# A change to a kernel

A Trainium2 kernel in raw Bass. Each change is traced through the code before it is run; then its result is given, and at the end why.

## The inputs

The reference program's inputs, by name, type and shape:

~~~text
x: float32 [128, 64, 384]
adj: float32 [128, 64, 64]
L0_gnn_Wl: float32 [2, 384, 384]
L0_gnn_bl: float32 [2, 384]
L0_gnn_Ws: float32 [2, 384, 384]
L0_gnn_bs: float32 [2, 384]
L0_gnn_Wr: float32 [2, 384, 384]
L0_gnn_br: float32 [2, 384]
L0_gnn_ln_w: float32 [2, 384]
L0_gnn_ln_b: float32 [2, 384]
L1_gnn_W_left: float32 [384, 384]
L1_gnn_b_left: float32 [384]
L1_gnn_W_self: float32 [384, 384]
L1_gnn_b_self: float32 [384]
L1_gnn_W_right: float32 [384, 384]
L1_gnn_b_right: float32 [384]
L1_gnn_gamma: float32 [384]
L1_gnn_beta: float32 [384]
~~~

## The kernel

This version passes the check below. Parts that the changes do not touch are left out, as marked.

~~~python
import concourse.bass as bass
from concourse import mybir
from contextlib import ExitStack
F32 = mybir.dt.float32
F32R = mybir.dt.float32r
ALU = mybir.AluOpType
ACT = mybir.ActivationFunctionType
AX = mybir.AxisListType
P = 128
NODES = 64
D = 384
CH = D // P
DX = D + 2
TILES = 64
PAIRS = TILES // 2
PHASES = 3
STEPS = PHASES * PAIRS
# ... lines 18 to 23 left out
LEFT, RIGHT, SELF = 0, 1, 2
ROW_GAMMA, ROW_BETA, ROW_LEFT, ROW_RIGHT, ROW_SELF = range(5)
PIECES = 3 * CH
Q = 32
QUARTERS = P // Q
# ... lines 29 to 31 left out
class Step:
    def __init__(self, phase, half, parity):
        self.half, self.parity = half, parity
        self.n = 2 * half + parity
        self.phase = self.n // PAIRS if isinstance(half, int) else phase
        self.g = self.n - PAIRS * self.phase
        self.bounded = self.phase != 1
        self.normal = self.n - (PAIRS if self.phase == 2 else 0)
    def before_bounded(self):
        return self.normal if self.bounded else PAIRS
    def ahead(self, k):
        parity = self.parity + k
        return Step(self.phase, self.half + parity // 2, parity % 2)
    def level(self):
        return self.phase > 0 and self.ahead(1).exists()
    def exists(self):
        return not isinstance(self.n, int) or 0 <= self.n < STEPS
    def tile(self, k):
        return 2 * self.n + k
    def slot(self, k):
# ... lines 52 to 58 stand in the diff
    return s.n if s.phase == 0 else s.n - PAIRS + FIRST_BY_BLOCKS
def at_least(eng, sem, value):
    if not isinstance(value, int) or value > 0:
        eng.wait_ge(sem, value)
PIECES_IN = {3 + 2 * i: 1 for i in range(PIECES)}
WRITTEN = 12
BIAS_IN = {21: RIGHT, 22: LEFT, 23: SELF}
def pieces_of(s):
    if not isinstance(s.n, int) or s.phase + 1 == PHASES or s.g not in PIECES_IN:
        return []
    first = sum(count for g, count in PIECES_IN.items() if g < s.g)
    return [(s.phase + 1, first + i) for i in range(PIECES_IN[s.g])]
def bias_of(s):
    if not isinstance(s.n, int) or s.phase + 1 == PHASES or s.g not in BIAS_IN:
        return None
    return BIAS_IN[s.g]
def walk(eng, body):
    for phase in range(PHASES):
        first, last = phase * PAIRS // 2, (phase + 1) * PAIRS // 2 - 1
        written = WRITTEN if phase + 1 < PHASES else 1
        for half in range(first, first + written):
            body(Step(phase, half, 0))
            body(Step(phase, half, 1))
        with eng.Fori(first + written, last - 1) as half:
            body(Step(phase, half, 0))
            body(Step(phase, half, 1))
        for half in (last - 1, last):
            body(Step(phase, half, 0))
            body(Step(phase, half, 1))
def adj_gnn_program(nc, x, adj, weights, vectors, identity, triangles, out):
    x_pairs = x.rearrange("(g k p) d -> g p k d", k=2, p=P)
    out_pairs = out.rearrange("(g k p) d -> g p k d", k=2, p=P)
    squares = nc.dram_tensor("squares", (2, P, QUARTERS, RUN), F32, kind="Internal").ap()
    ctx = ExitStack()
    with ctx:
# ... lines 94 to 106 left out
        turned = sb("turned", [P, QUARTERS, RUN])
# ... lines 108 to 157 left out
        source_blocks = nodes[:, :].rearrange("p (n q y) -> p q n y", q=QUARTERS, y=Q)
        moved = nodes[:, :].rearrange("p (a e) -> p a e", a=QUARTERS)
        moved_rows = nodes[:, :].rearrange("p (a n r) -> p n a r", a=QUARTERS, r=Q)
# ... lines 161 to 199 left out
        cross_turned = sem("cross_turned")
        blocks_moved = sem("blocks_moved")
        blocks_turned = sem("blocks_turned")
        cross_added = sem("cross_added")
# ... lines 204 to 216 left out
        blocks_placed = sem("blocks_placed")
# ... lines 218 to 232 left out
        rstd_done = sem("rstd_done")
# ... lines 234 to 236 left out
        def vector_row(phase, v, extra=0):
# ... lines 238 to 244 left out
        def _(sp):
            def load_x(s):
                at_least(sp, in_stats_done, 2 * s.n - 2)
                sp.dma_start(rows[:, bass.ds(2 * s.g, 2), :],
                             x_pairs[bass.ds(s.g, 1)].rearrange("g p k d -> p (g k) d")).then_inc(x_in[s.parity], 16)
            def load_residual(s):
                at_least(sp, post_done, s.tile(0) - 2)
                sp.dma_start(rows[:, bass.ds(2 * s.g, 2), :],
                             x_pairs[bass.ds(s.g, 1)].rearrange("g p k d -> p (g k) d")).then_inc(residual_in[s.parity], 16)
            def load_adj(s):
                at_least(sp, edge_done, s.n)
                sp.dma_start(adj_in[:, :, :], adj[:, bass.ds(2 * s.g, 2), :]).then_inc(adj_arrived, 16)
            def load_piece(phase, i):
                n = (phase - 1) * PIECES + i
                at_least(sp, piece_lo, n - 1)
                sp.dma_start(piece[:, n % 2], weights[phase, i]).then_inc(piece_in[n % 2], 16)
            def load_bias_rows(phase):
                if phase > 1:
                    for side in (LEFT, RIGHT):
                        sp.wait_ge(side_seeded[side], 2 * PAIRS * (phase - 1))
                    sp.wait_ge(self_seeded, 2 * PAIRS * (phase - 1))
                sp.dma_start(vector_rows[:, phase % 2, ROW_LEFT * D:(ROW_SELF + 1) * D].rearrange("p (v d) -> p v d", d=D),
                             vectors[phase, ROW_LEFT:ROW_SELF + 1].partition_broadcast(P)).then_inc(bias_rows_in[phase % 2], 16)
            def load_norm_rows(phase):
                if phase > 1:
                    sp.wait_ge(post_done, 2 * PAIRS * (phase - 1))
                sp.dma_start(vector_rows[:, phase % 2, ROW_GAMMA * D:(ROW_BETA + 1) * D].rearrange("p (v d) -> p v d", d=D),
                             vectors[phase, ROW_GAMMA:ROW_BETA + 1].partition_broadcast(P)).then_inc(norm_rows_in[phase % 2], 16)
            def store(s):
                at_least(sp, post_done, s.tile(2))
                sp.dma_start(out_pairs[bass.ds(s.g, 1)].rearrange("g p k d -> p (g k) d"), rows[:, bass.ds(2 * s.g, 2), :])\
                  .then_inc(out_written[s.parity], 16)
            def write_squares(s):
                sp.dma_start(squares[s.parity], turned[:, :, :]).then_inc(squares_out, 16)
            def read_squares(s):
                for q in range(QUARTERS):
                    sp.dma_start(moved[q * Q:(q + 1) * Q], squares[s.parity].rearrange("(a y) q e -> q y a e", y=Q)[q])\
                      .then_inc(nodes_in, 16)
# ... lines 283 to 289 stand in the diff
                for phase, i in pieces_of(s):
                    load_piece(phase, i)
                if s.phase == 1:
                    load_residual(s)
                if isinstance(s.n, int) and s.g == 8 and s.phase + 1 < PHASES:
                    load_bias_rows(s.phase + 1)
                if isinstance(s.n, int) and s.g == PAIRS - 3 and s.phase + 1 < PHASES:
                    load_norm_rows(s.phase + 1)
# ... lines 298 to 316 left out
            load_first(RIGHT, (0,), first_chunk_in)
            load_first_bias(RIGHT)
            load_first(RIGHT, (1, 2), first_in[RIGHT])
            load_first_bias(LEFT)
            load_first(LEFT, (0, 1, 2), first_in[LEFT])
            load_x(Step(0, 0, 1))
            load_first(SELF, (0, 1, 2), first_in[SELF])
            load_first_bias(SELF)
# ... lines 325 to 334 stand in the diff
            final = Step(2, STEPS // 2 - 1, 1)
            for k in range(2):
                sp.wait_ge(post_done, final.tile(k) + 1)
                sp.dma_start(out_pairs[final.g, :, k], rows[:, 2 * final.g + k]).then_inc(out_written[final.parity], 16)
            sp.wait_ge(out_written[0], 16 * PAIRS // 2)
            sp.wait_ge(out_written[1], 16 * (PAIRS // 2 + 1))
        @block.tensor
        def _(pe):
            def transpose_first(s, k):
                at_least(pe, score_summed, 2 * s.n)
                at_least(pe, cross_added, s.n)
# ... lines 346 to 349 left out
            def scores(s):
                pe.wait_ge(node_hi, s.n + 1)
                pe.wait_ge(node_lo, s.n + 1)
                at_least(pe, score_summed, 2 * s.n)
# ... lines 354 to 359 left out
            def turn_cross(s):
                pe.wait_ge(cross_packed, 4 * (s.n + 1))
                at_least(pe, cross_added, s.n)
                nc.tensor.matmul(edge_bank[:, 3 * P:4 * P], cross_pack, ident_r[:, :],
                                 start=True, stop=True, skip_group_check=True).then_inc(cross_turned, 1)
            def spread_max(s):
                pe.wait_ge(max_placed, s.n + 1 - PAIRS)
# ... lines 367 to 378 left out
            def weights_split(s, k, w, c):
                if isinstance(s.n, int) and s.g == 0 and k == 0:
# ... lines 381 to 384 left out
            def project_side(s, k, side, within=None):
                if isinstance(s.n, int) and (s.n, k, side) == (0, 0, RIGHT):
                    pe.wait_ge(first_split, 1)
                else:
                    pe.wait_ge(node_hi, s.n + 1)
                    pe.wait_ge(node_lo, s.n + 1)
                pe.wait_ge(side_seeded[side], s.tile(k) + 1)
                project(s, k, side, side_bank[side][k], side_product[side], within=within)
            def project_self(s, k, within=None):
                pe.wait_ge(self_seeded, s.tile(k) + 1)
                project(s, k, SELF, context_bank[k], self_product, within=within)
            def weigh(s, k):
# ... lines 397 to 399 left out
                for side in (RIGHT, LEFT):
                    pe.wait_ge(side_hi[side], s.tile(k) + 1)
                    pe.wait_ge(side_lo[side], s.tile(k) + 1)
                    for a, b in PASSES:
                        mm = nc.tensor.matmul(context_bank[k][:, 0:DX], attn_t[:, a, k, 1 - side], side_parts[:, side, b],
                                              start=False, stop=(side == LEFT and a == LO), skip_group_check=True)
                mm.then_inc(context_product, 1)
            def first_steps():
                s0, s1, s2, s3, s4, s5 = (Step(0, 0, 0).ahead(i) for i in range(6))
                scores(s0)
                project_side(s0, 0, RIGHT)
# ... lines 411 to 426 stand in the diff
                project_side(s1, 1, RIGHT)
                scores(s2)
                weigh(s1, 0)
                project_self(s1, 1)
                turn_cross(s2)
            def body(s):
                if isinstance(s.n, int) and s.n < 2:
                    return
                prev, nxt = s.ahead(-1), s.ahead(1)
                project_side(s, 0, RIGHT)
                if prev.exists():
                    weigh(prev, 1)
                project_side(s, 0, LEFT)
# ... lines 440 to 442 left out
                project_side(s, 1, RIGHT)
                if nxt.exists() and not by_blocks(nxt):
                    turn_cross(nxt)
                weigh(s, 0)
                project_side(s, 1, LEFT, within=(lambda: spread_max(nxt)) if nxt.exists() and not nxt.bounded else None)
# ... lines 448 to 455 left out
            for k in range(2):
                open_bank(side_bank[RIGHT][k])
                open_bank(side_bank[LEFT][k])
# ... lines 459 to 462 left out
            for k in range(2):
                transpose_first(Step(0, 0, 0), k)
# ... lines 465 to 467 left out
            weigh(Step(2, STEPS // 2 - 1, 1), 1)
        @block.scalar
        def _(act):
            def fill_source(s, k):
                if isinstance(s.n, int) and s.n in (1, 2):
                    act.wait_ge(first_moved, 2 * s.n)
                elif isinstance(s.n, int) and s.n == 3:
                    act.wait_ge(nodes_turned, 1)
                elif not isinstance(s.n, int) or s.n > 3:
# ... lines 477 to 483 left out
            def split_nodes(s):
                act.wait_ge(nodes_in, 16 * QUARTERS * (s.n - 1))
                nc.scalar.activation(node_rows(s, HI), moved_rows, ACT.Copy).then_inc(node_hi, 1)
            def split_first_nodes(s, k):
                act.wait_ge(first_moved, s.tile(k) + 1)
                nc.scalar.activation(node_t[:, s.parity, k, :, HI], first_bank[k][:, 0:D].rearrange("p (c r) -> p c r", c=CH), ACT.Copy)\
                  .then_inc(first_rounded if k == 0 else node_hi, 1)
            def copy_cross(s):
                act.wait_ge(scored, s.n + 1)
                at_least(act, score_summed, 2 * s.n)
                if by_blocks(s):
                    act.wait_ge(cross_added, s.n)
                    for copied in (cross_flat, cross_diagonal):
                        for half in HALVES:
                            nc.scalar.activation(copied[half], scores4[half, :, 1, half], ACT.Copy).then_inc(cross_packed, 1)
                    return
                if s.phase == 1:
                    act.wait_ge(cross_added, s.n)
                else:
                    at_least(act, cross_turned, s.n)
                for h, half in enumerate(HALVES):
                    nc.scalar.activation(cross_here[h], scores4[half, :, 1, half], ACT.Copy).then_inc(cross_packed, 1)
                for h, half in enumerate(HALVES):
                    nc.scalar.activation(cross_blocks[HALVES[1 - h], 1 + h], scores4[half, 1 - h, 1, half], ACT.Copy).then_inc(cross_packed, 1)
            def totals(s):
                act.wait_ge(max_bias_done, s.n + 1 - PAIRS)
                act.wait_ge(den_done, s.tile(0) - 2)
                for k in range(2):
                    nc.scalar.activation(score_copy[:, k], score[:, k], ACT.Exp, bias=max_bias[:, k:k + 1], scale=SCALE,
                                         accum_out=total[:, s.parity, k:k + 1]).then_inc(total_done, 1)
            def exponentials(s):
                if not s.bounded:
                    act.wait_ge(shift_done, s.n + 1 - PAIRS)
                    nc.scalar.activation(score[:, :, :], score[:, :, :], ACT.Exp, scale=SCALE).then_inc(exp_done, 2)
                    return
                act.wait_ge(cross_added, s.n + 1)
                at_least(act, den_done, s.tile(0) - 2)
                for k in range(2):
                    nc.scalar.activation(score[:, k], score[:, k], ACT.Exp, scale=SCALE,
                                         accum_out=total[:, s.parity, k:k + 1]).then_inc(exp_done, 1)
            def split_edges(s):
                act.wait_ge(blocks_placed, s.n + 1)
                at_least(act, context_product, s.tile(0))
                nc.scalar.activation(attn_t[:, HI].rearrange("p k u r -> p (k u r)"), edge_block[:, :, :, :].rearrange("p k u r -> p (k u r)"),
                                     ACT.Copy).then_inc(attn_hi, 1)
            def bias_row_here(s, k, w):
                if isinstance(s.n, int) and s.g == 0 and k == 0:
# ... lines 531 to 534 left out
            def seed_side(s, k, side):
                bias_row_here(s, k, side)
                at_least(act, side_lo[side], s.tile(k) - 1)
                nc.scalar.activation(side_bank[side][k][:, 0:D], vector_row(s.phase, ROW_LEFT + side), ACT.Copy)\
                  .then_inc(side_seeded[side], 1)
            def split_side(s, k, side):
                act.wait_ge(side_product[side], s.tile(k) + 1)
                at_least(act, context_product, s.tile(k))
                nc.scalar.activation(side_parts[:, side, HI, 0:D], side_bank[side][k][:, 0:D], ACT.Copy).then_inc(side_hi[side], 1)
            def seed_self(s, k):
                bias_row_here(s, k, SELF)
                prev = s.ahead(-1)
                if prev.exists() and prev.level():
                    act.wait_ge(squared, prev.tile(k) + 1 - 2 * PAIRS)
                else:
                    at_least(act, centred, s.tile(k) - 1)
                nc.scalar.activation(context_bank[k][:, 0:DX], vector_row(s.phase, ROW_SELF, 2), ACT.Copy)\
                  .then_inc(self_seeded, 1)
            def scale_self(s, k):
                act.wait_ge(self_product, s.tile(k) + 1)
                act.wait_ge(diag_done, s.n + 1)
                nc.scalar.activation(context_bank[k][:, 0:DX], context_bank[k][:, 0:DX], ACT.Identity,
                                     scale=diag[:, s.parity, k:k + 1]).then_inc(self_scaled, 1)
# ... lines 558 to 567 left out
            def level_bias(phase, w):
                n = 3 * (phase - 1) + list(BIAS_IN.values()).index(w)
                act.wait_ge(bias_rows_in[phase % 2], 16)
                at_least(act, piece_lo, phase * PIECES)
# ... lines 572 to 581 left out
            def split_first(w, i):
                act.wait_ge(first_chunk_in if (w, i) == (RIGHT, 0) else first_in[w], 16)
                nc.scalar.activation(piece_part(0, w * CH + i, HI), first_raw[:, w * CH + i], ACT.Copy).then_inc(first_hi[w], 1)
            def first_steps():
                s0, s1, s2, s3, s4, s5 = (Step(0, 0, 0).ahead(i) for i in range(6))
                fill_source(s0, 0)
                fill_source(s0, 1)
                split_first(RIGHT, 0)
                split_first_nodes(s0, 0)
# ... lines 591 to 646 stand in the diff
                if isinstance(s.n, int) and s.n < 2:
                    return
                prev, nxt, third = s.ahead(-1), s.ahead(1), s.ahead(3)
                pieces, averaged = pieces_of(s), pieces_of(s.ahead(-1))
                if nxt.exists():
                    split_nodes(nxt)
                if prev.exists() and prev.level():
                    square(prev, 0)
                seed_side(s, 1, RIGHT)
                split_side(s, 0, RIGHT)
                seed_self(s, 0)
# ... lines 658 to 660 left out
                if s.bounded:
                    split_edges(s)
                split_side(s, 0, LEFT)
                if not s.bounded:
                    split_edges(s)
                scale_self(s, 0)
                if nxt.exists():
                    copy_cross(nxt)
                seed_side(s, 1, LEFT)
# ... lines 670 to 677 left out
                split_side(s, 1, RIGHT)
                seed_self(s, 1)
                if nxt.exists() and nxt.bounded:
                    exponentials(nxt)
                if nxt.exists() and not nxt.bounded:
                    totals(nxt)
                if nxt.exists():
                    seed_side(nxt, 0, RIGHT)
                split_side(s, 1, LEFT)
                if nxt.exists() and not nxt.bounded:
                    exponentials(nxt)
                if nxt.exists():
                    seed_side(nxt, 0, LEFT)
                scale_self(s, 1)
# ... lines 692 to 696 left out
        def _(dve):
            def input_stats(s, k):
                if isinstance(s.n, int) and (s.n, k) == (0, 0):
# ... lines 700 to 702 left out
                at_least(dve, in_rstd_done, s.normal)
                nc.vector.bn_stats(in_stats[:, k], rows[:, s.slot(k)]).then_inc(in_stats_raw, 1)
            def gather_input(s, k):
                dve.wait_ge(in_stats_raw, 2 * s.normal + k + 1)
                nc.vector.memset(gate[:, k:k + 1], 0.0)
                nc.vector.bn_aggr(in_moments[:, k], in_stats[:, k]).then_inc(in_stats_done, 1)
            def input_shift(s):
                dve.wait_ge(in_rstd_done, s.normal + 1)
                at_least(dve, source_ready, s.tile(0))
                nc.vector.scalar_tensor_tensor(in_shift[:, :], in_moments[:, :, 0], -1.0, in_rstd[:, :],
                                               ALU.mult, ALU.mult).then_inc(in_shift_done, 1)
            def turn_nodes(s):
                dve.wait_ge(source_ready, s.tile(2))
                at_least(dve, squares_out, 16 * (s.n - 2))
                nc.vector.transpose(turned[:, :, :], source_blocks).then_inc(nodes_turned, 1)
# ... lines 718 to 720 left out
            def split_first_nodes(s, k):
                if k == 0:
                    dve.wait_ge(first_rounded, s.n + 1)
                else:
                    dve.wait_ge(node_hi, s.n + 1)
                nc.vector.tensor_tensor(node_t[:, s.parity, k, :, LO],
                                        first_bank[k][:, 0:D].rearrange("p (c r) -> p c r", c=CH),
                                        node_t[:, s.parity, k, :, HI].bitcast(F32), ALU.subtract).then_inc(first_split if k == 0 else node_lo, 1)
            def sum_scores(s):
                dve.wait_ge(cross_packed, 4 * (s.n + 1))
                for h, half in enumerate(HALVES):
                    copied = cross_flat[half] if by_blocks(s) else cross_here[h]
                    nc.vector.tensor_tensor(score[half], scores4[half, :, 0, half], copied.bitcast(F32),
                                            ALU.add).then_inc(score_summed, 1)
            def turn_blocks(s):
                dve.wait_ge(blocks_moved, QUARTERS * (block_index(s) + 1))
                nc.vector.transpose(turned_blocks, cross[:, 1].bitcast(F32)).then_inc(blocks_turned, 1)
            def add_cross(s):
                dve.wait_ge(score_summed, 2 * s.n + 2)
                if by_blocks(s):
                    dve.wait_ge(blocks_turned, block_index(s) + 1)
                    nc.vector.tensor_tensor(score[:, :, :], score[:, :, :], own_edge[:, :, :], ALU.add).then_inc(cross_added, 1)
                    return
                dve.wait_ge(cross_turned, turn_index(s) + 1)
                nc.vector.tensor_tensor(score[:, :, :], score[:, :, :], turned_cross, ALU.add).then_inc(cross_added, 1)
            def row_maximum(s):
                dve.wait_ge(cross_added, s.n + 1)
                nc.vector.tensor_reduce(row_max[:, :], score[:, :, :], op=ALU.max, axis=AX.X).then_inc(max_done, 1)
            def place_max(s):
                dve.wait_ge(max_done, s.n + 1 - PAIRS)
# ... lines 751 to 754 left out
            def shift_scores(s):
                dve.wait_ge(max_spread, s.n + 1 - PAIRS)
                dve.wait_ge(total_done, 2 * (s.n + 1 - PAIRS))
                nc.vector.tensor_tensor(score[:, :, :], score[:, :, :], max_rows, ALU.subtract).then_inc(shift_done, 1)
            def mask_edges(s):
                dve.wait_ge(exp_done, 2 * s.n + 2)
                dve.wait_ge(adj_arrived, 16 * (s.n + 1))
                at_least(dve, blocks_placed, s.n)
                at_least(dve, own_done, s.n)
                nc.vector.tensor_tensor(edge[:, :, :], score[:, :, :], adj_in[:, :, :], ALU.mult).then_inc(edge_done, 1)
            def denominator(s, k):
                dve.wait_ge(context_product, s.tile(k) + 1)
                dve.wait_ge(exp_done, 2 * s.n + 2)
                at_least(dve, den_sq_done, s.n)
                nc.vector.scalar_tensor_tensor(den[:, k:k + 1], total[:, s.parity, k:k + 1], GUARD, context_bank[k][:, D:D + 1],
                                               ALU.mult, ALU.add).then_inc(den_done, 1)
            def diagonal(s):
                dve.wait_ge(own_done, s.n + 1)
                nc.vector.tensor_reduce(diag[:, s.parity], own_edge[:, :, :], op=ALU.add, axis=AX.X).then_inc(diag_done, 1)
            def squared_denominator(s):
                dve.wait_ge(den_done, s.tile(2))
                at_least(dve, spread_done, s.n)
                nc.vector.tensor_tensor(den_sq[:, :], den[:, :], den[:, :], ALU.mult).then_inc(den_sq_done, 1)
# ... lines 778 to 790 left out
            def split_first(w, i):
                dve.wait_ge(first_hi[w], i + 1)
                nc.vector.tensor_tensor(piece_part(0, w * CH + i, LO), first_raw[:, w * CH + i],
                                        piece_part(0, w * CH + i, HI).bitcast(F32), ALU.subtract).then_inc(first_lo[w], 1)
            def split_edges(s):
                dve.wait_ge(attn_hi, s.n + 1)
                nc.vector.tensor_tensor(attn_t[:, LO].rearrange("p k u r -> p (k u r)"),
                                        edge_block[:, :, :, :].rearrange("p k u r -> p (k u r)"),
                                        attn_t[:, HI].rearrange("p k u r -> p (k u r)").bitcast(F32),
                                        ALU.subtract).then_inc(attn_lo, 1)
            def split_side(s, k, side):
                dve.wait_ge(side_hi[side], s.tile(k) + 1)
                nc.vector.tensor_tensor(side_parts[:, side, LO, 0:D], side_bank[side][k][:, 0:D],
                                        side_parts[:, side, HI, 0:D].bitcast(F32), ALU.subtract).then_inc(side_lo[side], 1)
# ... lines 805 to 807 left out
            def by_stats(s, k):
                return s.tile(k) if s.phase == 0 else 2 * PAIRS + k
# ... lines 810 to 813 left out
            def spreads(s):
                if s.level():
                    dve.wait_ge(squared, s.tile(2) - 2 * PAIRS)
                else:
                    dve.wait_ge(moments_done, s.tile(2))
                dve.wait_ge(den_sq_done, s.n + 1)
                nc.vector.scalar_tensor_tensor(spread[:, :], den_sq[:, :], GNN_EPS, moments[:, :, 1],
                                               ALU.mult, ALU.add).then_inc(spread_done, 1)
            def centre(s, k):
                if isinstance(s.n, int) and s.g == 0:
                    dve.wait_ge(norm_rows_in[s.phase % 2], 16 * (s.phase // 2 + 1))
                at_least(dve, post_done, s.tile(k) - 1)
# ... lines 826 to 834 left out
            def norm(s, k):
                dve.wait_ge(rstd_done, s.n + 1 if s.ahead(1).exists() else s.n + k + 1)
                dve.wait_ge(centred, s.tile(k) + 1)
                to, done = (rows[:, s.slot(k)], post_done) if s.phase == 0 else (context[:, k:k + 1], normed)
                nc.vector.scalar_tensor_tensor(to, context[:, k:k + 1], rstd[:, k:k + 1],
                                               vector_row(s.phase, ROW_BETA).unsqueeze(1),
                                               ALU.mult, ALU.add).then_inc(done, 1)
            def residual(s, k):
                dve.wait_ge(normed, s.tile(k) + 1 - 2 * PAIRS)
                if s.phase == 1:
                    dve.wait_ge(residual_in[s.parity], 16 * (s.half + 1 - PAIRS // 2))
                nc.vector.scalar_tensor_tensor(rows[:, s.slot(k)], context[:, k:k + 1], 0.0, rows[:, s.slot(k)], ALU.max, ALU.add).then_inc(post_done, 1)
            def gather_stats(s):
                input_stats(s, 0)
                input_stats(s, 1)
                gather_input(s, 0)
                gather_input(s, 1)
            def first_steps():
                s0, s1, s2, s3, s4, s5 = (Step(0, 0, 0).ahead(i) for i in range(6))
                gather_stats(s0)
                input_shift(s0)
                split_first(RIGHT, 0)
                split_first_nodes(s0, 0)
# ... lines 858 to 922 stand in the diff
                prev, nxt, third, fourth = s.ahead(-1), s.ahead(1), s.ahead(3), s.ahead(4)
                averaged = pieces_of(s.ahead(-1))
                diagonal(s)
                if nxt.exists():
                    split_nodes(nxt)
                if s.phase == 1 and fourth.exists() and fourth.bounded:
                    gather_stats(fourth)
                if prev.exists() and prev.level():
                    denominator(prev, 1)
                    squared_denominator(prev)
                    centre(prev, 1)
                elif prev.exists():
                    context_stats(prev, 1)
                    denominator(prev, 1)
                split_side(s, 0, RIGHT)
                if prev.exists() and not prev.level():
                    gather_moments(prev, 1)
                    squared_denominator(prev)
                    spreads(prev)
                if s.phase == 2 and fourth.exists() and fourth.bounded:
                    input_stats(fourth, 0)
                    input_stats(fourth, 1)
                if third.exists():
                    turn_nodes(third)
                split_side(s, 0, LEFT)
                split_edges(s)
                if prev.exists() and not prev.level():
                    centre(prev, 1)
                if nxt.exists():
                    sum_scores(nxt)
                if s.phase == 0 and fourth.exists() and fourth.bounded:
                    input_stats(fourth, 0)
                    input_stats(fourth, 1)
                if nxt.exists() and by_blocks(nxt) and s.phase < 2:
                    turn_blocks(nxt)
                if prev.exists() and not prev.level():
                    norm(prev, 0)
                if nxt.exists() and by_blocks(nxt) and s.phase == 2:
                    if fourth.exists():
                        gather_input(fourth, 0)
                        gather_input(fourth, 1)
                    turn_blocks(nxt)
                if nxt.exists():
                    add_cross(nxt)
                if nxt.exists() and not nxt.bounded:
                    row_maximum(nxt)
                    place_max(nxt)
                if prev.exists() and prev.level():
                    spreads(prev)
                if s.phase == 0 and fourth.exists() and fourth.bounded:
                    gather_input(fourth, 0)
                    gather_input(fourth, 1)
                if len(averaged) > 0:
                    split_piece(*averaged[0])
                if prev.exists() and prev.level() and s.phase != 1:
                    norm(prev, 0)
                if s.phase != 1:
                    if prev.exists() and prev.phase > 0:
                        residual(prev, 0)
                    split_side(s, 1, RIGHT)
                else:
                    split_side(s, 1, RIGHT)
                    if prev.level():
                        norm(prev, 0)
                    if nxt.exists() and not nxt.bounded:
# ... lines 988 to 990 left out
                if prev.exists():
                    norm(prev, 1)
                if not s.level():
                    context_stats(s, 0)
                denominator(s, 0)
                if s.level():
                    centre(s, 0)
                if nxt.exists() and nxt.bounded:
                    mask_edges(nxt)
                if not s.level():
                    gather_moments(s, 0)
                if fourth.exists() and fourth.bounded:
                    input_shift(fourth)
                if nxt.exists() and not nxt.bounded and s.phase != 1:
# ... lines 1005 to 1007 left out
                if not nxt.exists():
                    last_spread(s, 0)
                    split_side(s, 1, LEFT)
                    centre(s, 0)
                    norm(s, 0)
# ... lines 1013 to 1016 left out
                if nxt.exists() and not nxt.bounded:
                    mask_edges(nxt)
                split_side(s, 1, LEFT)
# ... lines 1020 to 1032 left out
            final = Step(2, STEPS // 2 - 1, 1)
            context_stats(final, 1)
            denominator(final, 1)
# ... lines 1036 to 1038 left out
            norm(final, 1)
            residual(final, 1)
        @block.gpsimd
        def _(pool):
            def input_rstd(s):
                pool.wait_ge(in_stats_done, 2 * s.normal + 2)
                at_least(pool, source_ready, s.tile(0))
                nc.gpsimd.tensor_tensor(in_spread[:, :], in_moments[:, :, 1], ln_eps[:, :], ALU.add).then_inc(in_spread_done, 1)
                pool.wait_ge(in_spread_done, s.normal + 1)
                nc.gpsimd.tensor_tensor(in_rstd[:, :], in_spread[:, :], minus_half[:, :], ALU.pow).then_inc(in_rstd_done, 1)
            def output_rstd(s):
                pool.wait_ge(spread_done, s.n + 1)
                nc.gpsimd.tensor_tensor(rstd[:, :], spread[:, :], minus_half[:, :], ALU.pow).then_inc(rstd_done, 1)
            def last_rstd(s, k):
                pool.wait_ge(spread_done, s.n + k + 1)
                nc.gpsimd.tensor_tensor(rstd[:, k:k + 1], spread[:, k:k + 1], minus_half[:, k:k + 1], ALU.pow).then_inc(rstd_done, 1)
            def move_blocks(s):
                pool.wait_ge(cross_packed, 4 * (s.n + 1))
                if s.phase == 0:
                    pool.wait_ge(rstd_done, s.n - 1)
                else:
                    pool.wait_ge(blocks_placed, s.n)
                copied = cross_flat.rearrange("p k (b j) -> p k b j", b=2).bitcast(F32)
                for q in range(QUARTERS):
                    r, here, other = q % 2, q * Q, (q ^ 1) * Q
                    at_least(pool, blocks_moved, QUARTERS * block_index(s) + q)
                    ones = vector_rows[other:other + Q, 0, 5 * D:5 * D + 1].unsqueeze(2).to_broadcast([Q, 2, Q])
                    block = copied[other:other + Q, :, r]
                    nc.gpsimd.tensor_tensor(cross_moved[here:here + Q, :, 1 - r], block, ones, ALU.mult).then_inc(blocks_moved, 1)
            def place_edges(s):
                pool.wait_ge(edge_done, s.n + 1)
                at_least(pool, diag_done, s.n)
                nc.gpsimd.tensor_tensor(own_edge[:, :, :], edge[:, :, :], tri[:, 4:5, :].to_broadcast([P, 2, NODES]), ALU.mult)\
                  .then_inc(own_done, 1)
                at_least(pool, attn_lo, s.n)
                nc.gpsimd.tensor_tensor(edge_block[:, :, :, :].rearrange("p k u (h j) -> p k (u h) j", h=2),
                                        edge[:, :, :].unsqueeze(2).to_broadcast([P, 2, 4, NODES]),
                                        tri[:, 0:4, :].unsqueeze(1).to_broadcast([P, 2, 4, NODES]), ALU.mult).then_inc(blocks_placed, 1)
            def first_steps():
                s0, s1, s2, s3, s4, s5 = (Step(0, 0, 0).ahead(i) for i in range(6))
                input_rstd(s0)
                input_rstd(s1)
                input_rstd(s2)
                pool.wait_ge(triangles_in, 16)
                place_edges(s0)
# ... lines 1084 to 1091 stand in the diff
                    return
                prev, nxt, fourth = s.ahead(-1), s.ahead(1), s.ahead(4)
                if nxt.exists() and by_blocks(nxt) and nxt.phase == 2:
                    move_blocks(nxt)
                    pool.wait_ge(blocks_moved, QUARTERS * (block_index(nxt) + 1))
                if prev.exists():
                    output_rstd(prev)
                if nxt.exists() and by_blocks(nxt) and nxt.phase == 0:
                    move_blocks(nxt)
                    pool.wait_ge(blocks_moved, QUARTERS * (block_index(nxt) + 1))
                if fourth.exists() and fourth.bounded:
                    input_rstd(fourth)
                if nxt.exists():
                    place_edges(nxt)
            pool.wait_ge(consts_set, 1)
            first_steps()
            walk(pool, body)
            for k in range(2):
                last_rstd(Step(2, STEPS // 2 - 1, 1), k)
# ... lines 1111 to 1139 left out
~~~

## The check

Each version is built for the chip and then run in the instruction-level simulator with its race detector on. The run must end, and the outputs must be finite and agree with the reference within bounds. A version can fail by a data race, a semaphore race, a deadlock, NaN or inf, wrong values, a read of memory that it has not written, or a refusal by the build. The simulator fills memory that was never written with NaN and refuses most reads of bytes that still belong to an earlier tile.

## Change 1, to the kernel above

~~~diff
--- before.py
+++ after.py
@@ -52,7 +52,7 @@
         return bass.ds(2 * self.g + k, 1)
 FIRST_BY_BLOCKS = 3
 def by_blocks(s):
-    return s.bounded and not (isinstance(s.n, int) and s.n < FIRST_BY_BLOCKS)
+    return s.phase == 0 and not (isinstance(s.n, int) and s.n < FIRST_BY_BLOCKS)
 def block_index(s):
     return s.normal - FIRST_BY_BLOCKS
 def turn_index(s):
@@ -283,7 +283,7 @@
             def body(s):
                 prev, nxt, after, third, fourth = s.ahead(-1), s.ahead(1), s.ahead(2), s.ahead(3), s.ahead(4)
                 first = isinstance(s.n, int) and s.n == 0
-                if fourth.exists() and fourth.phase == 0 and not first:
+                if fourth.exists() and fourth.phase == 0 and not (isinstance(s.n, int) and s.n < 2):
                     load_x(fourth)
                 if nxt.exists() and not first:
                     load_adj(nxt)
@@ -325,10 +325,11 @@
             load_adj(Step(0, 0, 0))
             sp.dma_start(tri[:, :, :], triangles).then_inc(triangles_in, 16)
             load_x(Step(0, 1, 0))
+            load_norm_rows(0)
+            load_x(Step(0, 1, 1))
+            load_x(Step(0, 2, 0))
             load_adj(Step(0, 0, 1))
-            load_x(Step(0, 1, 1))
-            load_norm_rows(0)
-            load_x(Step(0, 2, 0))
+            load_x(Step(0, 2, 1))
             sp.wait_ge(nodes_turned, 1)
             write_squares(Step(0, 1, 0))
             walk(sp, body)
@@ -411,16 +412,16 @@
                 turn_cross(s0)
                 project_side(s0, 1, RIGHT)
                 project_side(s0, 0, LEFT)
+                project_side(s0, 1, LEFT)
                 transpose_first(s1, 0)
-                project_side(s0, 1, LEFT)
                 transpose_first(s1, 1)
                 project_self(s0, 0)
                 project_self(s0, 1)
                 scores(s1)
+                project_side(s1, 0, RIGHT)
+                turn_cross(s1)
+                weigh(s0, 0)
                 project_side(s1, 0, LEFT)
-                weigh(s0, 0)
-                turn_cross(s1)
-                project_side(s1, 0, RIGHT)
                 weigh(s0, 1)
                 project_side(s1, 1, LEFT)
                 project_self(s1, 0)
@@ -591,56 +592,56 @@
                 act.wait_ge(banks_open, 1)
                 seed_side(s0, 0, RIGHT)
                 split_first_nodes(s0, 1)
+                seed_side(s0, 1, RIGHT)
                 split_first(RIGHT, 1)
                 split_first(RIGHT, 2)
                 seed_side(s0, 0, LEFT)
-                seed_side(s0, 1, RIGHT)
+                seed_side(s0, 1, LEFT)
+                copy_cross(s0)
                 split_first(LEFT, 0)
-                copy_cross(s0)
                 split_first(LEFT, 1)
                 split_first(LEFT, 2)
-                seed_side(s0, 1, LEFT)
+                split_side(s0, 0, RIGHT)
                 split_first(SELF, 0)
                 split_first(SELF, 1)
                 seed_self(s0, 0)
+                seed_self(s0, 1)
+                split_first(SELF, 2)
                 fill_source(s1, 0)
                 fill_source(s1, 1)
-                seed_self(s0, 1)
+                exponentials(s0)
                 split_side(s0, 0, LEFT)
                 split_first_nodes(s1, 0)
-                split_first(SELF, 2)
-                exponentials(s0)
+                split_first_nodes(s1, 1)
+                seed_side(s1, 0, RIGHT)
                 seed_side(s1, 0, LEFT)
-                split_first_nodes(s1, 1)
                 fill_source(s2, 0)
                 fill_source(s2, 1)
-                split_side(s0, 0, RIGHT)
+                split_edges(s0)
+                copy_cross(s1)
                 scale_self(s0, 0)
-                split_edges(s0)
-                scale_self(s0, 1)
-                copy_cross(s1)
                 fill_source(s3, 0)
                 fill_source(s3, 1)
-                seed_side(s1, 0, RIGHT)
+                scale_self(s0, 1)
                 split_side(s0, 1, RIGHT)
                 split_side(s0, 1, LEFT)
+                exponentials(s1)
                 seed_side(s1, 1, RIGHT)
                 seed_side(s1, 1, LEFT)
-                exponentials(s1)
                 seed_self(s1, 0)
+                split_side(s1, 0, LEFT)
                 split_side(s1, 0, RIGHT)
-                split_side(s1, 0, LEFT)
+                split_edges(s1)
                 split_nodes(s2)
-                split_edges(s1)
                 seed_side(s2, 0, RIGHT)
                 scale_self(s1, 0)
                 fill_source(s4, 0)
                 fill_source(s4, 1)
+                seed_self(s1, 1)
                 seed_side(s2, 0, LEFT)
-                seed_self(s1, 1)
                 copy_cross(s2)
+                split_side(s1, 1, RIGHT)
                 split_side(s1, 1, LEFT)
-                split_side(s1, 1, RIGHT)
                 scale_self(s1, 1)
                 exponentials(s2)
             def body(s):
@@ -858,65 +859,65 @@
                 split_first_nodes(s0, 1)
                 split_first(RIGHT, 1)
                 split_first(RIGHT, 2)
+                sum_scores(s0)
                 split_first(LEFT, 0)
                 gather_stats(s1)
-                sum_scores(s0)
                 split_first(LEFT, 1)
-                add_cross(s0)
+                split_first(LEFT, 2)
+                split_side(s0, 0, RIGHT)
                 input_shift(s1)
-                split_first(LEFT, 2)
                 split_first(SELF, 0)
                 split_first(SELF, 1)
+                add_cross(s0)
                 gather_stats(s2)
+                mask_edges(s0)
+                split_first(SELF, 2)
                 split_side(s0, 0, LEFT)
                 split_first_nodes(s1, 0)
-                split_first(SELF, 2)
                 input_shift(s2)
-                mask_edges(s0)
+                split_first_nodes(s1, 1)
                 gather_stats(s3)
+                turn_nodes(s2)
+                split_edges(s0)
                 diagonal(s0)
-                split_first_nodes(s1, 1)
-                turn_nodes(s2)
-                split_side(s0, 0, RIGHT)
-                split_edges(s0)
                 input_shift(s3)
                 gather_stats(s4)
                 sum_scores(s1)
+                add_cross(s1)
                 turn_nodes(s3)
                 split_side(s0, 1, RIGHT)
                 split_side(s0, 1, LEFT)
                 context_stats(s0, 0)
-                add_cross(s1)
+                denominator(s0, 0)
+                input_shift(s4)
                 gather_moments(s0, 0)
-                input_shift(s4)
-                denominator(s0, 0)
+                mask_edges(s1)
                 centre(s0, 0)
-                mask_edges(s1)
+                gather_stats(s5)
                 denominator(s0, 1)
                 context_stats(s0, 1)
-                squared_denominator(s0)
+                diagonal(s1)
                 gather_moments(s0, 1)
-                diagonal(s1)
                 split_side(s1, 0, RIGHT)
-                gather_stats(s5)
+                split_edges(s1)
                 split_nodes(s2)
-                split_edges(s1)
                 split_side(s1, 0, LEFT)
                 centre(s0, 1)
+                squared_denominator(s0)
+                spreads(s0)
                 turn_nodes(s4)
-                spreads(s0)
+                norm(s0, 0)
+                denominator(s1, 0)
+                norm(s0, 1)
+                sum_scores(s2)
                 input_shift(s5)
                 context_stats(s1, 0)
-                denominator(s1, 0)
-                sum_scores(s2)
+                add_cross(s2)
+                split_side(s1, 1, RIGHT)
+                split_side(s1, 1, LEFT)
+                mask_edges(s2)
                 gather_moments(s1, 0)
-                split_side(s1, 1, RIGHT)
-                add_cross(s2)
-                split_side(s1, 1, LEFT)
-                norm(s0, 0)
-                mask_edges(s2)
                 centre(s1, 0)
-                norm(s0, 1)
             def body(s):
                 if isinstance(s.n, int) and s.n < 2:
                     return
@@ -1084,8 +1085,8 @@
                 input_rstd(s3)
                 input_rstd(s4)
                 place_edges(s1)
+                output_rstd(s0)
                 input_rstd(s5)
-                output_rstd(s0)
                 place_edges(s2)
             def body(s):
                 if isinstance(s.n, int) and s.n < 2:
~~~

### Trace

1. Hunks in diff order.
 - `by_blocks`: phase 2 leaves the block path. Touches `cross_*`, `own_edge`, `blocks_*`, `cross_turned`.
 - SP body: `load_x(fourth)` is skipped for n < 2.
 - SP prologue: reordered, and loads `Step(0, 2, 1)` (n = 5).
 - PE `first_steps`: s0 and s1 projections, transposes, `turn_cross(s1)`, `weigh(s0, 0)` reordered.
 - ACT `first_steps`: seeds, splits, copies, fills, scales reordered.
 - DVE `first_steps`: sums, stats, norms reordered.
 - Pool: `output_rstd(s0)` precedes `input_rstd(s5)`.

2. SP. Is x for n = 5 loaded once? Body(1) formerly had fourth = 5; it is now skipped and the prologue issues it. Body(2) starts at 6. Parity 1 still receives 1, 3, 5 in order. `load_x(5)` waits `in_stats_done` >= 8, met after DVE's `gather_stats(s3)`. `load_x(4)` waits 6, after `gather_stats(s2)`, which precedes `mask_edges(s0)`. `load_adj(1)` then waits `edge_done` >= 1, which of the adjacency loads needs only adj 0. No cycle: none of these DVE entries waits on a later SP load.

3. Does the squares path cycle? `write_squares(Step(0, 1, 0))` follows `load_x(5)`. DVE's `turn_nodes(s3)` waits `squares_out` >= 16; it stands after `gather_stats(s3)`, so SP has passed by then.

4. ACT/DVE/PE around s0. ACT `exponentials(s0)` waits `cross_added` 1. DVE `add_cross(s0)` waits `cross_turned` 1, PE's `turn_cross(s0)` waits `cross_packed` 4, and ACT's `copy_cross(s0)` is earlier than `exponentials(s0)`. ACT `seed_side(s1, 0, LEFT)` waits `side_lo[LEFT]` 1; DVE's split follows `mask_edges(s0)`, which needs only `exponentials(s0)`. Closed.

5. Around s1. DVE `add_cross(s1)` needs PE's `turn_cross(s1)`, behind `project_side(s1, 0, RIGHT)`, which waits `side_seeded[RIGHT]` 3; ACT seeds that before `copy_cross(s1)`. `mask_edges(s1)` waits `exp_done` 4; ACT's `exponentials(s1)` follows only s0 splits and scaling. `seed_self(s1, 0)` waits `centred` 1, given by `centre(s0, 0)` after that mask. `denominator(s1, 0)` overwrites `den` column 0 only after `den_sq_done` 1, since `squared_denominator(s0)` now precedes it.

6. Around s2. `norm(s0, 0)` waits `rstd_done` 1; Pool issues `output_rstd(s0)` after `place_edges(s1)`, without waiting for stats of s5. `centre(s1, 0)` waits `post_done` 1, and `norm(s0, 0)` is earlier. `copy_cross(s2)` waits `cross_turned` 2, met. ACT `exponentials(s2)` needs `den_done` 2, given early. The read of squares for n = 2 and parts of `fill_source` are left out. No printed line shows a race or cycle in the prologue.

7. Now `by_blocks`. Phase 2 covers n = 64 to 95. Does `turn_index` fit? Turns in phase 0: n = 0, 1, 2, that is 3. In phase 1: 32 more, total 35. For n = 64, `turn_index` is 64 - 32 + 3 = 35, so DVE waits `cross_turned` >= 36, the turn of step 64. This agrees. The Pool branch for `nxt.phase == 2` is no longer taken, and `turn_blocks` is skipped consistently; PE now issues `turn_cross(nxt)`.

8. Does the copy side use the same count? ACT body(63) has nxt = 64: half is the integer 32, parity 0, so phase = 64 // 32 = 2. `copy_cross(64)` waits `scored` 65 and `score_summed` 128, both attainable: PE and DVE have finished the score work of 63 and lower. `by_blocks` is now false, so control reaches `if s.phase == 1:`, false, and then `else: at_least(act, cross_turned, s.n)`, a wait for `cross_turned` >= 64.

9. Who can raise it? `turn_cross` is the only printed increment of `cross_turned`. By step 7 the count is 35 after turn 63. Turn 64 begins with `pe.wait_ge(cross_packed, 4 * (s.n + 1))`, 260. Through step 63, `copy_cross` gave four per step, 256. The missing four come from the very `copy_cross(64)` that ACT is holding behind its wait. PE waits on ACT and ACT waits on PE. Even after every turn of the program the total would be 67.

10. Was that `else` right before? It served only n = 0, 1, 2, where turns equal n; phase 2 returned early through the block branch. The line was not changed with `by_blocks`. DVE then stalls in `sum_scores(64)` on `cross_packed` 260, and nothing else frees ACT.

11. Weighing: the prologue reorder closes on the printed waits. The wait at the step 63 to 64 boundary is impossible on every schedule: 35 against 64, with the next increment behind the blocked engine. Forecast: a deadlock at entry to phase 2.

Verdict before the run: it deadlocks (chance of passing: 3 in 100).

### Result

The version deadlocked.

~~~text
DeadlockException: Deadlock detected!
simulate(): machine quiescent with 13 timeline(s) still parked — deadlock:
  Core 0: ACT waits for PE, PE waits for ACT.
  The program has branches, so an instruction said to be still to come may never run.
  Core 0: ACT is stuck at I-12011 (Activation, kernel.py:506): cross_turned (Sem153) is 35 and must be >= 64. PE I-7445 (Matmult, kernel.py:364) would add 1, but comes 1 instruction after I-7444, where PE is stuck; 7 more instructions would add to it.
  Core 0: PE is stuck at I-7444 (EventSemaphore, just before kernel.py:364): cross_packed (Sem152) is 256 and must be >= 260. ACT I-12011 (Activation, kernel.py:506) would add 
~~~

## Trying a fix

Steps 8 and 9 found this: `cross_turned` is 35 against ACT's 64, and PE lacks `cross_packed` 260 (the message is cut). Phase 2 needs phase 1's `cross_added` wait. Also, `by_blocks(nxt)` now skips DVE's phase-2 `gather_input(fourth, ...)` calls, so `in_stats_done` would stop.

~~~diff
--- before.py
+++ after.py
@@ -499,5 +499,5 @@
                             nc.scalar.activation(copied[half], scores4[half, :, 1, half], ACT.Copy).then_inc(cross_packed, 1)
                     return
-                if s.phase == 1:
+                if s.phase > 0:
                     act.wait_ge(cross_added, s.n)
                 else:
@@ -959,9 +959,7 @@
                 if prev.exists() and not prev.level():
                     norm(prev, 0)
-                if nxt.exists() and by_blocks(nxt) and s.phase == 2:
-                    if fourth.exists():
-                        gather_input(fourth, 0)
-                        gather_input(fourth, 1)
-                    turn_blocks(nxt)
+                if s.phase == 2 and fourth.exists():
+                    gather_input(fourth, 0)
+                    gather_input(fourth, 1)
                 if nxt.exists():
                     add_cross(nxt)
~~~

At step 64 `cross_added` reaches 64 through `add_cross(63)`, which itself waited for turn 63, so ACT may refill the pack and PE gets 260. The gathers return at their old place, feeding `input_rstd` and `input_shift`. The turn path then runs in phase 2 as in phase 1. The remaining risk is a left-out line that counts by blocks, or an ordering that the dropped Pool waits used to supply; the printed lines show neither. Chance of passing: 85 in 100.

The patched version passed the check.

The run passed, so no left-out line defeats the two edits, which were tested only together and in the simulator, not on a chip. They cure the fault. The first try's "Phase 2 needs phase 1's `cross_added` wait" is false: `cross_turned` at `turn_index(s)` names the turn in question. The wait used adds no order: before `copy_cross` of step n, ACT runs `exponentials` of step n - 1, which already follows `add_cross` of step n - 1. Phase 2's block branch in `move_blocks` stays dead.

## Why change 1 failed

The rule comes from the code: a wait must ask for a count that its producer can reach without anything that the waiter does only after that wait. The passing kernel had the same `else`, protected because phase 2 returned through the block branch, and for n = 0 to 2 turns equal n. Second rule: work inside a dead branch that the program still needs must get a new home. A chip would hang too: the Trainium skill's page on debugging hangs lists unsatisfiable semaphore waits as a cause.

The trace in hindsight. Steps 8 and 9 decided it. Step 7: "`turn_blocks` is skipped consistently" misses that the same branch held `gather_input`. Its loss would leave `input_rstd` of step 68 waiting for `in_stats_done` 74 against 72 (not run); the patched version restores the calls. Step 9: "Even after every turn" gives 67, which would satisfy 64, so only the circular wait proves the case.

Step 4: "needs only `exponentials(s0)`" omits `adj_arrived` 16, which the earlier `load_adj(Step(0, 0, 0))` supplies. Step 5: "follows only s0 splits and scaling" omits two `fill_source` calls of s3, which wait `nodes_turned` 1. Also in step 5, "now precedes it" is no change: `squared_denominator(s0)` stood before `denominator(s1, 0)` in the old order too. Step 6 rests partly on left-out lines.

Step 8: "the score work of 63 and lower" accounts for `score_summed` 128 but not for `scored` 65, which needs the scores of step 64 itself; ACT stuck at the later `cross_turned` wait shows that it was met. The pass of the patched version bears out the prologue's new order.

To carry over. When a predicate moves a phase to another path, recompute every wait on the newly reached branch against the producer's actual count, and list any unrelated work that lived inside the branch now dead.
